# A change to a kernel

A Trainium2 kernel in raw Bass. Each change is traced through the code before it is run; then its result is given, and at the end why.

## The inputs

From the reference program:

~~~python
kernel_name = 'mk_hybrid_d1_jaxref_r8_379b2b'
~~~

The reference program's inputs, by name, type and shape:

~~~text
L0_attn_a_x: float32 [4, 512, 128]
L0_attn_a_Wq: float32 [128, 128]
L0_attn_a_Wk: float32 [128, 128]
L0_attn_a_Wv: float32 [128, 128]
L0_attn_a_Wo: float32 [128, 128]
L0_attn_a_bo: float32 [128]
L0_attn_b_A: float32 [256, 16]
L0_attn_b_Bm: float32 [256, 16]
L0_attn_b_Cm: float32 [16, 256]
L0_attn_b_Dv: float32 [256]
L0_attn_b_W_dt: float32 [256, 1]
L0_attn_b_conv_w: float32 [256, 1, 3]
L0_attn_b_W_in: float32 [512, 128]
L0_attn_b_W_out: float32 [128, 256]
L0_ffn_Wg: float32 [8, 128]
L0_ffn_bg: float32 [8]
L0_ffn_bias: float32 [8]
L0_ffn_W1: float32 [8, 512, 128]
L0_ffn_b1: float32 [8, 512]
L0_ffn_W2: float32 [8, 128, 512]
L0_ffn_b2: float32 [8, 128]
L0_ffn_Ws1: float32 [512, 128]
L0_ffn_bs1: float32 [512]
L0_ffn_Ws2: float32 [128, 512]
L0_ffn_bs2: float32 [128]
~~~

## The kernel

This version passes the check below. Parts that the changes do not touch are left out, as marked.

~~~python
from contextlib import ExitStack
import numpy as np
import concourse.bass as bass
from concourse import mybir
ALU = mybir.AluOpType
ACT = mybir.ActivationFunctionType
AX = mybir.AxisListType
F32 = mybir.dt.float32
F16 = mybir.dt.float16
I32 = mybir.dt.int32
BF16 = mybir.dt.bfloat16
P = 128
D = 128
B = 4
L = 512
TT = L // P
H = 16
HD = D // H
W2 = 64
MAX_AT = 6 * HD
E = 8
X = E + 1
F = 512
C = F // P
N = 16
ED = 256
# ... lines 27 to 30 left out
FFNS = 2
# ... lines 32 to 37 left out
PROBS = sum(L - P * j for j in range(TT))
# ... lines 39 to 48 left out
X_SCALE = 2.0 ** 12
# ... lines 50 to 58 left out
        after = n + 1 < PAIRS
# ... lines 60 to 74 left out
                      5: [("kT", a + 1, 0), ("qT", a + 1, 0)], 6: [("kT", a + 1, 1), ("qT", a + 1, 1)]}.get(p, [])
    return order + [("w", QUADS - 1), ("at", B - 1), ("wo", B - 1)]
# ... lines 77 to 84 stand in the diff
BASE_AT = ROW_AT + NT
# ... lines 86 to 92 stand in the diff
    def of_shared(r, b):
        return [("su", r, b, c) for c in range(C)]
# ... lines 95 to 130 left out
AT = {unit: i for i, unit in enumerate(bank_order())}
def bank_of(unit):
# ... lines 133 to 140 stand in the diff
                        cos_in, sin_in, ident_dram, neg_eye_in, mask_qk_in, mask_kq_in, out):
    with ExitStack() as ctx:
        def sb(name, shape, dt=F32):
            return ctx.enter_context(nc.sbuf_tensor(name, shape, dt))
        def sem(name):
            return ctx.enter_context(nc.semaphore(name))
        ps = ctx.enter_context(nc.psum_tensor("ps", [P, 8, 512], F32))
# ... lines 148 to 155 left out
        gate_rows = sb("gate_rows", [2, TT, E])
        a_mat = sb("a_mat", [P, 2, N])
        bm = sb("bm", [P, 2, N])
        cm = sb("cm", [N, ED])
# ... lines 160 to 167 stand in the diff
        ident16 = sb("ident16", [P, P], BF16)
        neg_eye = sb("neg_eye", [P, 2, P], BF16)
# ... lines 170 to 176 left out
        x_all = sb("x_all", [P, B, TT, D])
        bias_rows = sb("bias_rows", [P, F], BF16)
        grids = sb("grids", [P, GRIDS])
        counts = sb("counts", [P, 2, P], BF16)
        ident_f16 = sb("ident_f16", [P, P], F16)
        stats = sb("stats", [P, TT, 6])
        mean_sum = sb("mean_sum", [P, TT])
        mean_dif = sb("mean_dif", [P, TT])
        sq_sum = sb("sq_sum", [P, TT])
        mean = sb("mean", [P, TT])
        spacer = sb("spacer", [P, 1])
        var_eps = sb("var_eps", [P, TT])
# ... lines 189 to 191 left out
        qk_sb = sb("qk_sb", [P, TT, 2 * D])
        xout = qk_sb[:, 0:2, :].rearrange("p a (b d) -> p (a b) d", d=D)
        rope_c = sb("rope_c", [P, TT, 2 * D])
# ... lines 195 to 200 left out
        heads_arena = sb("heads_arena", [P, 8192])
# ... lines 202 to 204 left out
        probs = sb("probs", [P, 2, 2, PROBS])
# ... lines 206 to 218 left out
        two_rows = sb("two_rows", [P, TT, 2])
        row_sum = sb("row_sum", [P, TT])
        idx = sb("idx", [P, FFNS, B, TT, 2], I32)
        of_row = sb("of_row", [P, TT, 2, E])
        wts_raw = sb("wts_raw", [P, TT, 2])
        wts = sb("wts", [P, FFNS, B, TT, 2])
# ... lines 225 to 227 left out
        expert_of = sb("expert_of", [P, NT])
        tiles_past = sb("tiles_past", [P, NT])
        first_row = sb("first_row", [P, NT])
# ... lines 231 to 236 stand in the diff
        tops_part = sb("tops_part", [P, 2 * PIECES])
# ... lines 238 to 247 left out
        def part(t, at, shape, dt=F32):
            size = int(np.prod(shape)) * (1 if dt == F32 else 2) // (1 if dt == F32 else 4)
            names = " ".join("abcd"[:len(shape)])
# ... lines 251 to 274 stand in the diff
        diff = part(q_words, 2048, [2, L])
        decay, step = (q_words[0:N, 3072 + L * i:3072 + L * (i + 1)] for i in range(2))
        k_words = k_tok[:].rearrange("p t h w -> p (t h w)").bitcast(F32)
        u_in = k_words[0:N, 0:L]
# ... lines 279 to 292 stand in the diff
        consts_in = sem("consts_in")
        ident_in = sem("ident_in")
        ffn_in = sem("ffn_in")
        scan_in = sem("scan_in")
        pads_set = sem("pads_set")
# ... lines 298 to 318 left out
        bias_added = sem("bias_added")
# ... lines 320 to 326 stand in the diff
        rows_ready = sem("rows_ready")
        x16_ready = sem("x16_ready")
# ... lines 329 to 331 left out
        scattered = [sem(f"scattered{b}") for b in range(B)]
        map_ready = sem("map_ready")
        bias_ready = sem("bias_ready")
        own_high_ready = sem("own_high_ready")
        own_low_ready = sem("own_low_ready")
        xg_loaded = [sem(f"xg_loaded{i}") for i in range(XG)]
        high_t_ready = sem("high_t_ready")
        low_t_ready = sem("low_t_ready")
        y_stored = [sem(f"y_stored{i}") for i in range(YT)]
        gathered = [sem(f"gathered{i}") for i in range(2)]
        combined = sem("combined")
# ... lines 343 to 355 left out
                      (mask_kq, mask_kq_in), (wo, wo_in), (bo, bo_in)]
# ... lines 357 to 363 stand in the diff
        def whole_row(t):
            return t.rearrange("p e f -> p (e f)" if len(t.shape) == 3 else "p e c d -> p (e c d)")
# ... lines 366 to 378 left out
        def _(sp):
            sp.dma_start(x_all[:, 0], x_dram[0]).then_inc(x_loaded[0], 16)
            sp.dma_start(ident[:], ident_dram).then_inc(ident_in, 16)
            for dst, src in attn_loads:
                sp.dma_start(whole(dst), src).then_inc(consts_in, 16)
            sp.dma_start(x_all[:, 1], x_dram[1]).then_inc(x_loaded[1], 16)
            for dst, src in ffn_loads:
                sp.dma_start(whole(dst), src).then_inc(ffn_in, 16)
            for b in (2, 3):
# ... lines 388 to 418 stand in the diff
                sp.wait_ge(combined, B + b + 1)
                sp.dma_start(out_dram[b], x_all[:, b]).then_inc(out_stored, 16)
            sp.wait_ge(out_stored, 16 * B)
        @block.gpsimd
        def _(pool):
            def inverse_root(n):
# ... lines 425 to 431 stand in the diff
            nc.gpsimd.memset(q_tok[:].bitcast(I32), 0)
            nc.gpsimd.memset(k_tok[:].bitcast(I32), 0).then_inc(pads_set, 1)
            pool.wait_ge(pads_set, 2)
            nc.gpsimd.memset(k_tok[:, :, :, MAX_AT:MAX_AT + 2], -1.0).then_inc(pads_set, 1)
            nc.gpsimd.memset(v_tok[:], 0.0).then_inc(pads_set, 1)
            pool.wait_ge(pads_set, 4)
            nc.gpsimd.memset(v_tok[:, :, :, :, HD:HD + 1], 1.0).then_inc(pads_set, 1)
# ... lines 439 to 448 left out
            def link(ins):
                steps[0] += 1
                ins.then_inc(pool_step, 1)
                pool.wait_ge(pool_step, steps[0])
# ... lines 453 to 493 left out
            for a in range(1, B):
# ... lines 495 to 498 left out
                if a == 1:
                    pool.wait_ge(tops_found, 1)
                    nc.gpsimd.partition_all_reduce(bounds[:, 0:3], tops[:, 0:3], P,
                                                   bass.bass_isa.ReduceOp.max).then_inc(bounds_ready, 1)
            norms = [B]
            def next_root():
                inverse_root(norms[0])
# ... lines 506 to 566 stand in the diff
                if i >= 2:
                    scatter(1, i - 2)
# ... lines 569 to 576 stand in the diff
                act.wait_ge(slot_full[slot_of(unit)], filled(unit))
# ... lines 578 to 647 left out
            nc.scalar.copy(wa[:], ps[0:N, of, 0:1]).then_inc(bank_free[of], 1)
            of = take2(("sw",))
            nc.scalar.copy(step_w[:], ps[:, of, 0:STEP_AT + N]).then_inc(bank_free[of], 1)
            def tokens_T(r, b):
                g = r * B + b
                of = take2(("gx", r, b))
                if g >= 2:
                    act.wait_ge(x16_ready, g - 1)
                nc.scalar.copy(xnT2[:, b % 2, :], ps[:, of, :]).then_inc(bank_free[of], 1)
# ... lines 657 to 667 stand in the diff
                    of = take2(("su", r, b, c))
                    if c == 0 and g >= 1:
                        act.wait_ge(own_low_ready, 2 * g)
                    nc.scalar.activation(hid[:, c, :], ps[:, of, :], ACT.Gelu, bias=b1[:, E * C + c:E * C + c + 1],
                                         scale=up_back[:]).then_inc(bank_free[of], 1)
                    if c % 2 == 1:
                        act.wait_ge(bank_free[of], count_of(("su", r, b, c)))
                        act.wait_ge(bank_free[bank_of(("su", r, b, c - 1))], count_of(("su", r, b, c - 1)))
                        if g >= 1:
                            before = ("sd", (g - 1) // B, (g - 1) % B)
                            act.wait_ge(bank_full[bank_of(before)], count_of(before))
                        two = slice(c - 1, c + 1)
                        nc.scalar.activation(hid16[:, 0, two], hid[:, two], ACT.Identity,
                                             scale=hid_scale[:]).then_inc(own_high_ready, 1)
            def route_T(r, b):
                g = r * B + b
                of = take2(("rt", r, b))
                if g >= 1:
                    before = ("ba", (g - 1) // B, (g - 1) % B)
                    act.wait_ge(bank_full[bank_of(before)], count_of(before))
                nc.scalar.copy(routeT[:], ps[0:X, of, :]).then_inc(bank_free[of], 1)
            def tiles(r):
                for s in range(NT):
                    n = r * NT + s
                    of = take2(("up", r, s))
                    if n >= HT:
                        act.wait_ge(low_t_ready, n - HT + 1)
                    nc.scalar.activation(hid_t[:, n % HT, :], ps[:, of, :], ACT.Gelu, scale=up_back[:]).then_inc(bank_free[of], 1)
                    act.wait_ge(bank_free[of], count_of(("up", r, s)))
                    if n >= HT:
                        before = ("dn", (n - HT) // NT, (n - HT) % NT)
                        act.wait_ge(bank_full[bank_of(before)], count_of(before))
                    nc.scalar.activation(hid16_t[:, n % HT, 0, :], hid_t[:, n % HT, :], ACT.Identity,
                                         scale=hid_scale[:]).then_inc(high_t_ready, 1)
# ... lines 702 to 753 left out
        def _(pe):
# ... lines 755 to 923 left out
            def give2(unit):
                assert AT[unit] == given[0], unit
                given[0] += 1
                if AT[unit] >= BANKS:
                    pe.wait_ge(bank_free[bank_of(unit)], count_of(unit) - 1)
                return bank_of(unit)
            def read2(unit):
                pe.wait_ge(bank_free[bank_of(unit)], count_of(unit))
            def full(unit, mm):
                mm.then_inc(bank_full[bank_of(unit)], 1)
            to = give2(("wa",))
            for c in range(2):
                mm = pe.matmul(ps[0:N, to, 0:1], a_mat[:, c, :], wdt[:, c:c + 1], start=(c == 0), stop=(c == 1))
# ... lines 937 to 942 stand in the diff
            def tokens_T(r, b):
                g = r * B + b
                to = give2(("gx", r, b))
                for t in range(TT):
                    pe.wait_ge(xf_ready, g * TT + t + 1)
                    mm = pe.transpose(ps[:, to, t * P:(t + 1) * P], xf[:, b % 2, t, :], ident[:])
                full(("gx", r, b), mm)
# ... lines 950 to 955 stand in the diff
                    mm = pe.matmul(ps[:, to, t * E:(t + 1) * E], xnT2[:, b % 2, t * P:(t + 1) * P], wg[:], start=False,
# ... lines 957 to 999 left out
            def tiles(r):
                pe.wait_ge(map_ready, r + 1)
                pe.wait_ge(bias_ready, 1)
# ... lines 1003 to 1012 stand in the diff
                    to = give2(("up", r, s))
                    for c in range(C):
                        pe.matmul(ps[:, to, c * P:(c + 1) * P], bias_rows[:, c * P:(c + 1) * P],
                                  which[:, s:s + 1].broadcast_to([P, P]), start=(c == 0), stop=False, skip_group_check=True)
                    read2(("tr", r, s))
                    for c in range(C):
                        for w, v in PRODUCTS:
                            mm = pe.matmul(ps[:, to, c * P:(c + 1) * P],
                                           w1[:, w, bass.ds(expert[s], 1), c * P:(c + 1) * P].rearrange("p o f -> p (o f)"),
                                           xgT[:, (r * NT + s) % GT, v, :], start=False, stop=(v == 1), skip_group_check=True)
                    full(("up", r, s), mm)
                def down(s):
                    n = r * NT + s
                    to = give2(("dn", r, s))
                    pe.wait_ge(low_t_ready, n + 1)
                    for c in range(C):
                        for k, (w, v) in enumerate(PRODUCTS):
                            mm = pe.matmul(ps[:, to, 0:D], hid16_t[:, n % HT, v, c * P:(c + 1) * P],
                                           w2[:, w, bass.ds(expert[s], 1), c, :].rearrange("p o d -> p (o d)"),
                                           start=(c == 0 and k == 0), stop=(c == C - 1 and k == 2))
                    full(("dn", r, s), mm)
                for k in range(NT + LAG):
                    if k < NT:
                        turn(k)
                    if 1 <= k <= NT:
                        up(k - 1)
                    if k >= LAG:
                        down(k - LAG)
# ... lines 1041 to 1045 left out
                full(("sx", b), mm)
            def scan_project(b):
# ... lines 1048 to 1054 stand in the diff
                for name, k in (("xs", 2), ("xc", 0)):
                    for c in range(2):
# ... lines 1057 to 1108 left out
        def _(dve):
            class Links:
                def __init__(self, semaphore):
                    self.semaphore, self.n = semaphore, 0
                def __call__(self, ins):
                    self.n += 1
                    ins.then_inc(self.semaphore, 1)
                    dve.wait_ge(self.semaphore, self.n)
            pre_link = Links(pre_step)
            core_link = Links(core_step)
            post_link = Links(post_step)
# ... lines 1120 to 1126 stand in the diff
                mean_e, sq_e, mean_o, sq_o = (stats[:, :, i] for i in (1, 2, 4, 5))
                nc.vector.tensor_tensor(mean_sum[:], mean_e, mean_o, ALU.add)
# ... lines 1129 to 1136 stand in the diff
                for t in range(TT):
                    nc.vector.tensor_scalar(to[:, t, :], src[:, t, :], mean[:, t:t + 1], rstd[:, t:t + 1],
                                            ALU.subtract, ALU.mult).then_inc(ready, 1)
            def rope_first():
                of = take(("qk", 0))
                even, odd = slice(0, HD, 2), slice(1, HD, 2)
                for t in range(TT):
# ... lines 1144 to 1150 left out
                    for to, part in ((even, odd), (odd, even)):
                        ins = nc.vector.tensor_tensor(s_to[:, :, :, to], qk[:, :, :, part], all_heads(sin, to), ALU.mult)
# ... lines 1153 to 1310 left out
            def tokens(r, b):
                g = r * B + b
                if g >= 2:
                    before = ("gx", (g - 2) // B, (g - 2) % B)
                    dve.wait_ge(bank_full[bank_of(before)], count_of(before))
                    dve.wait_ge(rows_ready, g - 1)
                next_apply(x_all[:, b], xf[:, b % 2], xf_ready)
            def tokens_split(r, b):
                g = r * B + b
                dve.wait_ge(bank_free[bank_of(("gx", r, b))], count_of(("gx", r, b)))
# ... lines 1321 to 1329 stand in the diff
                dve.wait_ge(bank_free[bank_of(("gg", r, b))], count_of(("gg", r, b)))
                for t in range(TT):
                    ins = nc.vector.max(best[:, t, :], sc[:, t, :])
# ... lines 1333 to 1335 left out
                for t in range(TT):
                    ins = nc.vector.match_replace(left[:, t, :], taken[:, t, :], sc[:, t, :], -2.0)
                post_link(ins)
                if g >= 1:
                    for name in ("gr", "rt"):
                        before = (name, (g - 1) // B, (g - 1) % B)
# ... lines 1342 to 1346 left out
            def place(r, b):
# ... lines 1348 to 1352 left out
                post_link(nc.vector.tensor_tensor(rows_of[:], earlier[:, 0:TT], filled_rows[:].unsqueeze(1).broadcast_to([P, TT, E]),
                                                  ALU.add))
                nc.vector.tensor_tensor(filled_rows[:], earlier[:, TT], filled_rows[:], ALU.add).then_inc(bank_free[of], 1)
                post_link(nc.vector.tensor_tensor(rows_of[:], rows_of[:], sel[:], ALU.mult))
# ... lines 1357 to 1362 stand in the diff
                post_link(nc.vector.tensor_tensor(of_row[:], of_row[:], route[:, :, 0:E].unsqueeze(2).broadcast_to([P, TT, 2, E]),
                                                  ALU.mult))
                post_link(nc.vector.tensor_reduce(wts_raw[:], of_row[:], AX.X, ALU.add))
                post_link(nc.vector.tensor_scalar(wts[:, r, b], wts_raw[:], down_back[:], None, ALU.mult))
            def map_tiles(r):
                dve.wait_ge(bank_free[bank_of(("gr", r, B - 1))], count_of(("gr", r, B - 1)))
# ... lines 1369 to 1375 left out
                post_link(nc.vector.tensor_reduce(expert_of[:], past[:], AX.X, ALU.add))
                post_link(nc.vector.tensor_tensor(past[:], past[:], tiles_of[:].unsqueeze(1).broadcast_to([P, NT, E]), ALU.mult))
                post_link(nc.vector.tensor_reduce(tiles_past[:], past[:], AX.X, ALU.add))
# ... lines 1379 to 1384 stand in the diff
            def shared_low(r, b):
                g = r * B + b
                for half in range(2):
                    two = slice(2 * half, 2 * half + 2)
                    dve.wait_ge(own_high_ready, g * 2 + half + 1)
                    nc.vector.scalar_tensor_tensor(hid16[:, 1, two], hid[:, two], hid_scale[:], hid16[:, 0, two], ALU.mult,
                                                   ALU.subtract).then_inc(own_low_ready, 1)
            def shared_add(r, b):
# ... lines 1393 to 1398 left out
                nc.vector.tensor_tensor(x_flat, ps[:, of, :], x_flat, ALU.add).then_inc(bank_free[of], 1)
                dve.wait_ge(bank_free[of], count_of(("ba", r, b)))
            def tiles(r):
                def turned(s):
                    n = r * NT + s
                    of = take2(("tr", r, s))
                    if n >= GT:
                        before = ("up", (n - GT) // NT, (n - GT) % NT)
# ... lines 1407 to 1423 stand in the diff
                    if 1 <= k - 1 <= NT:
                        low(k - 2)
                    if k >= LAG:
# ... lines 1427 to 1436 stand in the diff
                ins.then_inc(combined, 1)
                dve.wait_ge(combined, r * B + b + 1)
            def scan_apply(b):
                if b >= 2:
                    dve.wait_ge(residual_ready, b - 1)
                    dve.wait_ge(bank_full[bank_of(("sx", b - 2))], count_of(("sx", b - 2)))
# ... lines 1443 to 1454 left out
            def scan_conv(b):
                for c in range(2):
                    dve.wait_ge(centre_ready, b * 2 + c + 1)
                    ins = nc.vector.scalar_tensor_tensor(xcv[:, b % 2, c, 1:L], ps[:, bank_of(("xc", b, c)), 0:L - 1], conv[:, c, 0:1],
                                                         xcv[:, b % 2, c, 1:L], ALU.mult, ALU.add)
                post_link(ins)
                for c in range(2):
                    of = bank_of(("xc", b, c))
                    ins = nc.vector.scalar_tensor_tensor(xcv[:, b % 2, c, 0:L - 1], ps[:, of, 1:L], conv[:, c, 2:3],
                                                         xcv[:, b % 2, c, 0:L - 1], ALU.mult, ALU.add).then_inc(bank_free[of], 1)
            def scan_y(b):
# ... lines 1466 to 1474 left out
                for c in range(2):
                    dve.wait_ge(bank_free[bank_of(("xc", b, c))], count_of(("xc", b, c)))
                    ins = nc.vector.tensor_tensor(diff[:, c, :], xcv[:, b % 2, c, :], y[:, c, :], ALU.subtract)
                ins.then_inc(diff_ready, 1)
                dve.wait_ge(diff_ready, b + 1)
            def scan_z(b):
                for c in range(2):
                    dve.wait_ge(gate_ready, b * 2 + c + 1)
                    post_link(nc.vector.tensor_tensor(diff[:, c, :], diff[:, c, :], gate[:, c, :], ALU.mult))
                    if b >= 1:
                        dve.wait_ge(bank_full[bank_of(("mo", b - 1))], count_of(("mo", b - 1)))
                    nc.vector.tensor_tensor(z[:, c, :], diff[:, c, :], y[:, c, :], ALU.add).then_inc(z_ready, 1)
            def scan_add(b):
                of = take2(("mo", b))
                dve.wait_ge(residual_ready, b + 1)
                x_flat = x_all[:, b].rearrange("p t d -> p (t d)")
                nc.vector.tensor_tensor(x_flat, ps[:, of, :], x_flat, ALU.add).then_inc(bank_free[of], 1)
# ... lines 1492 to 1500 stand in the diff
                    place(0, i - 1)
# ... lines 1502 to 1509 left out
            for i in range(B + 2):
# ... lines 1511 to 1527 left out
                if i >= 2:
# ... lines 1529 to 1535 stand in the diff
                    tokens(1, i - 1)
# ... lines 1537 to 1540 left out
def shape_constants():
# ... lines 1542 to 1545 left out
    scale = np.array([1.0 / HD, 1.0])[:, None]
# ... lines 1547 to 1549 left out
    def halves(a):
        return np.tile(a.reshape(2, W2, P).transpose(1, 0, 2), (2, 1, 1)).astype(mybir.dt.np(BF16))
    later = np.arange(P)[None, :] > np.arange(P)[:, None]
    rows = np.arange(P)
    grids = np.zeros((P, GRIDS), np.float32)
    grids[:, 0:TILES_OF] = P * np.arange(TILES_OF)
    grids[:, S_AT:S_AT + NT] = np.arange(NT)
    grids[:, ROW_AT:ROW_AT + NT] = P * np.arange(NT)
    grids[:, BASE_AT:BASE_AT + E] = B * L * np.arange(E)
# ... lines 1559 to 1564 stand in the diff
        "neg_eye": halves(NEG_ROOT * np.eye(P)),
        "mask_qk": halves(-NEG_ROOT * later), "mask_kq": halves(-NEG_ROOT * later.T),
    }
def kernel(**inputs):
# ... lines 1569 to 1575 left out
    arrays = {
# ... lines 1577 to 1595 left out
        "b1e": np.tile(a["L0_ffn_b1"], (3, 1)),
# ... lines 1597 to 1608 left out
~~~

## The check

Each version is built for the chip and then run in the instruction-level simulator with its race detector on. The run must end, and the outputs must be finite and agree with the reference within bounds. A version can fail by a data race, a semaphore race, a deadlock, NaN or inf, wrong values, a read of memory that it has not written, or a refusal by the build. The simulator fills memory that was never written with NaN and refuses most reads of bytes that still belong to an earlier tile. The race detector takes semaphore waits and drains, with what follows from them, as order. Queue order serves between TensorE's matmuls and transposes, except in the row-tile case below; on another engine it does not order a compute instruction's write after an earlier compute instruction's read, whatever the distance. It also counts as data races, when nothing orders them, two engines on one PSUM bank and 32-partition quadrant, reads included; two matmuls from different row tiles of one tiling mode into one bank and quadrant; and two Pool instructions in which different Q7 cores both read or both write the same 16 partitions, the cores being counted from each operand's start partition. A wait on an engine's compute instruction covers its earlier compute instructions. Most reads of SBUF or PSUM bytes last written under another tensor's name are refused, padding included.

## Change 1, to the kernel above

~~~diff
--- before.py
+++ after.py
@@ -77,8 +77,10 @@
 TURN = {unit: i for i, unit in enumerate(ring_order())}
 NT = 2 * B * L // P + E - 1
 ROWS = 17 * 1024
+ROW = 2 * D + 4
+RESULTS = 2 * B * L + 4 * P
 TILES_OF = B * L // P
-XG, GT, HT, YT = 4, 3, 3, 4
+XG, GT, HT, YT = 7, 3, 3, 4
 LAG = 3
 S_AT = TILES_OF
 ROW_AT = S_AT + NT
@@ -86,7 +88,9 @@
 ONES_AT = BASE_AT + E
 MOD_AT = ONES_AT + E
 PART_AT = MOD_AT + 1
-GRIDS = PART_AT + 3
+TOK_AT = PART_AT + 3
+FILL_AT = TOK_AT + B * TT
+GRIDS = FILL_AT + ROW
 BANKS = 8
 def bank_order():
     order = [("wa",), ("sw",)]
@@ -133,8 +137,6 @@
     return AT[unit] % BANKS
 def count_of(unit):
     return AT[unit] // BANKS + 1
-def uses(r, s, of, n):
-    return r * len(range(s % of, n, of)) + s // of + 1
 def hybrid_block_kernel(nc, x_in, wqkv_in, wo_in, bo_in, w1_in, b1_in, w2_in, b2_in, wg_in, gate_rows_in,
                         a_in, bm_in, cm_in, dv_in, wdt_in, conv_in, win_in, win_rows_in, wout_in, b1e_in, grids_in,
                         counts_in,
@@ -160,8 +162,6 @@
         dv = sb("dv", [P, 2])
         wdt = sb("wdt", [P, 2])
         conv = sb("conv", [P, 2, K])
-        win_rows = sb("win_rows", [P, 2, D])
-        wout = sb("wout", [P, 2, D])
         cos = sb("cos", [P, TT, 2, HD])
         sin = sb("sin", [P, TT, 2, HD])
         ident = sb("ident", [P, P])
@@ -231,6 +231,8 @@
         which = sb("which", [P, NT], BF16)
         tile_expert = sb("tile_expert", [P, NT], I32)
         tile_row = sb("tile_row", [P, NT], I32)
+        list_end = sb("list_end", [P, NT])
+        goes_to = sb("goes_to", [P, YT], I32)
         arena = sb("arena", [P, 2 * X * F])
         w1_raw = arena[:, 0:X * F].rearrange("p (e f) -> p e f", e=X)
         w2_raw = arena[:, X * F:2 * X * F].rearrange("p (e c d) -> p e c d", e=X, c=C)
@@ -251,24 +253,24 @@
             sizes = dict(zip("abcd", shape))
             flat = t[:, at:at + size]
             return (flat if dt == F32 else flat.bitcast(dt)).rearrange(f"p ({names}) -> p {names}", **sizes)
+        probs_words = probs[:].rearrange("p a b c -> p (a b c)")
         xf = part(heads_arena, 0, [2, TT, D])
         xnT2 = part(heads_arena, 1024, [2, L])
-        xrow = part(heads_arena, 2048, [2, TT, 2, D], F16)
+        xrow = part(probs_words, 3584, [2, TT, ROW], F16)
+        xrow_words = probs_words[:, 3584:3584 + TT * ROW].rearrange("p (a t w) -> p a t w", a=2, t=TT)
         x16T = part(heads_arena, 3072, [2, 2, L], F16)
         xsf = part(heads_arena, 4096, [2, TT, D])
         xsT = part(heads_arena, 5120, [2, L])
         xs = part(heads_arena, 6144, [2, 2, L])
         hid = part(arena, 0, [C, L])
         hid16 = part(arena, 2048, [2, C, L], F16)
-        yg = part(arena, 4096, [2, 2, TT, D])
-        xg = part(arena, 6144, [XG, 2 * D], F16)
+        yg = part(arena, 4096, [2, TT, 2, D])
         xgT = part(arena, 6656, [GT, 2, P], F16)
         hid_t = part(arena, 7040, [HT, F])
         y_t = part(arena, 8576, [YT, D])
-        probs_words = probs[:].rearrange("p a b c -> p (a b c)")
         xcv = part(probs_words, 0, [2, 2, L])
         hid16_t = part(probs_words, 2048, [HT, 2, F], F16)
-        bias_tmp = probs_words[:, 3584:5120]
+        bias_tmp = heads_arena[:, 2048:3072]
         q_words = q_tok[:].rearrange("p a t h w -> p (a t h w)").bitcast(F32)
         y = part(q_words, 0, [2, L])
         gate = part(q_words, 1024, [2, L])
@@ -279,14 +281,18 @@
         state = k_words[0:N, L:3 * L].rearrange("p (a l) -> p a l", a=2)
         bias_parts = k_words[:, 3 * L:4 * L].bitcast(BF16).rearrange("p (a f) -> p a f", a=2)
         win = rope_c[:].rearrange("p t d -> p (t d)")[:, 0:2 * ED]
+        win_rows, wout = (rope_c[:].rearrange("p t d -> p (t d)")[:, i:i + 2 * D].rearrange("p (c d) -> p c d", c=2)
+                          for i in (2 * ED, 2 * ED + 2 * D))
         b1e = rope_s[:].rearrange("p t d -> p (t d)")[0:3 * E, 0:F]
         v_words = v_tok[:].rearrange("p a t h w -> p (a t h w)")
+        qk_words = qk_sb[:].rearrange("p t d -> p (t d)")
         z = part(v_words, 0, [2, L])
-        xf_scaled = part(v_words, 1024, [TT, D])
+        xg = part(qk_words, 0, [XG, ROW], F16)
+        xg_words = qk_words[:, 0:XG * ROW // 2].rearrange("p (a w) -> p a w", a=XG)
         over = part(v_words, 1536, [E, TILES_OF])
         past = part(v_words, 1536 + E * TILES_OF, [NT, E])
-        rows_dram = nc.dram_tensor("rows_dram", [ROWS, 2 * D], F16, kind="Internal")
-        y_dram = nc.dram_tensor("y_dram", [ROWS, D], F32, kind="Internal")
+        rows_dram = [nc.dram_tensor(f"rows_dram{r}", [ROWS, ROW], F16, kind="Internal") for r in range(FFNS)]
+        y_dram = nc.dram_tensor("y_dram", [RESULTS, D], F32, kind="Internal")
         slot_full = [sem(f"slot_full{s}") for s in range(RING)]
         slot_free = [sem(f"slot_free{s}") for s in range(RING)]
         x_loaded = [sem(f"x_loaded{b}") for b in range(B)]
@@ -320,7 +326,8 @@
         bank_full = [sem(f"bank_full{i}") for i in range(BANKS)]
         bank_free = [sem(f"bank_free{i}") for i in range(BANKS)]
         late_in = sem("late_in")
-        zero_set = sem("zero_set")
+        goes_to_ready = sem("goes_to_ready")
+        scale_rows_ready = sem("scale_rows_ready")
         zeroed = sem("zeroed")
         post_step = sem("post_step")
         xf_ready = sem("xf_ready")
@@ -357,7 +364,7 @@
         ffn_loads = [(wg, wg_in), (gate_rows, gate_rows_in), (w1_raw, w1_in),
                      (b1, b1_in), (w2_raw, w2_in), (b2, b2_in), (grids, grids_in), (counts, counts_in)]
         scan_loads = [(a_mat, a_in), (bm, bm_in), (cm, cm_in), (dv, dv_in), (wdt, wdt_in), (conv, conv_in),
-                      (win_rows, win_rows_in), (wout, wout_in)]
+                      ]
         block = ctx.enter_context(nc.Block())
         def whole(t):
             return t[:] if not isinstance(t, bass.AP) else t
@@ -388,31 +395,33 @@
                 sp.dma_start(x_all[:, b], x_dram[b]).then_inc(x_loaded[b], 16)
             for dst, src in scan_loads:
                 sp.dma_start(whole(dst), src).then_inc(scan_in, 16)
-            sp.wait_ge(zero_set, 1)
-            for dram, zeros in ((rows_dram, bias_rows[:].bitcast(F16)), (y_dram, bias_rows[:].bitcast(F32))):
-                sp.dma_start(dram.ap().rearrange("(n p k) d -> p n (k d)", p=P, k=2),
-                             zeros.unsqueeze(1).broadcast_to([P, ROWS // (2 * P), zeros.shape[1]])).then_inc(zeroed, 16)
+            sp.wait_ge(ffn_in, 16 * len(ffn_loads))
+            fill = grids[:, FILL_AT:FILL_AT + ROW].bitcast(F16)
+            for r in range(FFNS):
+                sp.dma_start(rows_dram[r].ap().rearrange("(n p k) d -> p n (k d)", p=P, k=2),
+                             fill.unsqueeze(1).broadcast_to([P, ROWS // (2 * P), 2 * ROW])).then_inc(zeroed, 16)
             sp.wait_ge(slot_free[slot_of(("wo", B - 1))], filled(("wo", B - 1)))
             sp.dma_start(win, win_in).then_inc(late_in, 16)
+            sp.dma_start(win_rows, win_rows_in).then_inc(late_in, 16)
+            sp.dma_start(wout, wout_in).then_inc(late_in, 16)
             sp.dma_start(b1e, b1e_in).then_inc(late_in, 16)
             def tiles(r):
-                def load(s):
-                    sp.wait_ge(bank_full[bank_of(("tr", r, s - XG))], count_of(("tr", r, s - XG))) if s >= XG else None
-                    row = sp.value_load(tile_row[0:1, s:s + 1], min_val=0, max_val=ROWS - P)
-                    sp.dma_start(xg[:, s % XG, :], rows_dram.ap()[bass.ds(row, P), :]).then_inc(xg_loaded[s % XG], 16)
-                def store(s):
-                    sp.wait_ge(bank_free[bank_of(("dn", r, s))], count_of(("dn", r, s)))
-                    row = sp.value_load(tile_row[0:1, s:s + 1], min_val=0, max_val=ROWS - P)
-                    sp.dma_start(y_dram.ap()[bass.ds(row, P), :], y_t[:, s % YT, :]).then_inc(y_stored[s % YT], 16)
                 sp.wait_ge(map_ready, r + 1)
                 for b in range(B):
                     sp.wait_ge(scattered[b], 16 * 2 * TT * (r + 1))
-                for s in range(XG):
-                    load(s)
                 for s in range(NT):
-                    if s + XG < NT:
-                        load(s + XG)
-                    store(s)
+                    n = r * NT + s
+                    if n >= XG:
+                        sp.wait_ge(goes_to_ready, n - XG + 1)
+                    row = sp.value_load(tile_row[0:1, s:s + 1], min_val=0, max_val=ROWS - P)
+                    sp.dma_start(xg[:, n % XG, :], rows_dram[r].ap()[bass.ds(row, P), :]).then_inc(xg_loaded[n % XG], 16)
+                for q in range(YT):
+                    sp.wait_ge(y_stored[q], 16 * len(range(q, (r + 1) * NT, YT)))
+                for b in range(B):
+                    if (r, b) >= (0, 2):
+                        sp.wait_ge(combined, r * B + b - 1)
+                    sp.dma_start(yg[:, b % 2], y_dram.ap()[2 * L * b:2 * L * (b + 1), :].rearrange("(t p k) d -> p t k d", t=TT, k=2)
+                                 ).then_inc(gathered[b % 2], 16)
             tiles(0)
             tiles(1)
             for b in range(B):
@@ -425,7 +434,7 @@
                 pool.wait_ge(var_ready, n + 1)
                 nc.gpsimd.tensor_tensor(rstd[:], var_eps[:], minus_half[:], ALU.pow).then_inc(rstd_ready, 1)
             nc.gpsimd.memset(minus_half[:], -0.5).then_inc(pads_set, 1)
-            nc.gpsimd.memset(bias_rows[:].bitcast(I32), 0).then_inc(zero_set, 1)
+            nc.gpsimd.memset(bias_rows[:].bitcast(I32), 0)
             nc.gpsimd.memset(ones[:], 1.0)
             pool.wait_ge(pads_set, 1)
             inverse_root(0)
@@ -506,61 +515,57 @@
                 norms[0] += 1
             def bias_table():
                 pool.wait_ge(scales_ready, 1)
-                pool.wait_ge(late_in, 32)
-                pool.wait_ge(zeroed, 32)
+                pool.wait_ge(late_in, 64)
                 rows = slice(0, 3 * E)
-                scaled, rest, part = (bias_tmp[rows, i * F:(i + 1) * F] for i in range(3))
+                scaled, rest = (bias_tmp[rows, i * F:(i + 1) * F] for i in range(2))
                 high, low = bias_parts[rows, 0, :], bias_parts[rows, 1, :]
                 link(nc.gpsimd.tensor_scalar(scaled, b1e, up_scale[rows], X_SCALE, ALU.mult, ALU.mult))
                 link(nc.gpsimd.tensor_copy(high, scaled))
                 link(nc.gpsimd.tensor_tensor(rest, scaled, high, ALU.subtract))
                 link(nc.gpsimd.tensor_copy(low, rest))
                 link(nc.gpsimd.tensor_tensor(rest, rest, low, ALU.subtract))
-                nc.gpsimd.tensor_scalar(part, high, grids[rows, PART_AT:PART_AT + 1], None, ALU.mult)
+                link(nc.gpsimd.tensor_scalar(rest, rest, grids[rows, PART_AT + 2:PART_AT + 3], None, ALU.mult))
                 link(nc.gpsimd.tensor_scalar(scaled, low, grids[rows, PART_AT + 1:PART_AT + 2], None, ALU.mult))
-                link(nc.gpsimd.tensor_tensor(part, part, scaled, ALU.add))
-                link(nc.gpsimd.tensor_scalar(rest, rest, grids[rows, PART_AT + 2:PART_AT + 3], None, ALU.mult))
-                nc.gpsimd.tensor_tensor(bias_rows[rows, :], part, rest, ALU.add).then_inc(bias_ready, 1)
+                link(nc.gpsimd.tensor_tensor(rest, rest, scaled, ALU.add))
+                link(nc.gpsimd.tensor_scalar(scaled, high, grids[rows, PART_AT:PART_AT + 1], None, ALU.mult))
+                nc.gpsimd.tensor_tensor(bias_rows[rows, :], rest, scaled, ALU.add).then_inc(bias_ready, 1)
             def split_rows(r, b):
                 g = r * B + b
                 pool.wait_ge(xf_ready, TT * (g + 1))
                 if g >= 2:
                     pool.wait_ge(scattered[(b - 2) % B], 16 * 2 * TT * ((g - 2) // B + 1))
-                high, low = (xrow[:, b % 2, :, k, :] for k in range(2))
-                link(nc.gpsimd.tensor_scalar(high, xf[:, b % 2], X_SCALE, None, ALU.mult))
-                link(nc.gpsimd.tensor_scalar(xf_scaled[:], xf[:, b % 2], X_SCALE, None, ALU.mult))
-                nc.gpsimd.tensor_tensor(low, xf_scaled[:], high, ALU.subtract).then_inc(rows_ready, 1)
+                high, low = (xrow[:, b % 2, :, k * D:(k + 1) * D] for k in range(2))
+                link(nc.gpsimd.tensor_copy(high, xf[:, b % 2]))
+                nc.gpsimd.tensor_tensor(low, xf[:, b % 2], high, ALU.subtract).then_inc(rows_ready, 1)
             def scatter(r, b):
                 g = r * B + b
                 pool.wait_ge(idx_ready, g + 1)
                 pool.wait_ge(rows_ready, g + 1)
                 for t in range(TT):
                     for k in range(2):
-                        nc.gpsimd.indirect_dma_start(rows_dram.ap(), bass.IndirectOffsetOnAxis(ap=idx[:, r, b, t, k:k + 1], axis=0),
-                                                     xrow[:, b % 2, t].rearrange("p k d -> p (k d)"), None).then_inc(scattered[b], 16)
-            def gather(r, b):
-                if b == 0:
-                    for q in range(YT):
-                        pool.wait_ge(y_stored[q], 16 * (r + 1) * len(range(q, NT, YT)))
-                if (r, b) >= (0, 2):
-                    pool.wait_ge(combined, r * B + b - 1)
-                for k in range(2):
-                    for t in range(TT):
-                        nc.gpsimd.indirect_dma_start(yg[:, b % 2, k, t, :], None, y_dram.ap(),
-                                                     bass.IndirectOffsetOnAxis(ap=idx[:, r, b, t, k:k + 1], axis=0)
-                                                     ).then_inc(gathered[b % 2], 16)
+                        nc.gpsimd.indirect_dma_start(rows_dram[r].ap(), bass.IndirectOffsetOnAxis(ap=idx[:, r, b, t, k:k + 1], axis=0),
+                                                     xrow[:, b % 2, t, :], None).then_inc(scattered[b], 16)
+            def tiles(r):
+                for s in range(NT):
+                    n = r * NT + s
+                    pool.wait_ge(goes_to_ready, n + 1)
+                    pool.wait_ge(bank_free[bank_of(("dn", r, s))], count_of(("dn", r, s)))
+                    nc.gpsimd.indirect_dma_start(y_dram.ap(), bass.IndirectOffsetOnAxis(ap=goes_to[:, n % YT:n % YT + 1], axis=0),
+                                                 y_t[:, n % YT, :], None).then_inc(y_stored[n % YT], 16)
             for i in range(B + 1):
                 if i < B:
                     next_root()
-                if i == 0:
-                    bias_table()
                 if i < B:
                     split_rows(0, i)
+                if i == 1:
+                    pool.wait_ge(zeroed, 32)
                 if i >= 1:
                     scatter(0, i - 1)
+                if i == 1:
+                    bias_table()
+            tiles(0)
             for i in range(B + 2):
                 if i < B:
-                    gather(0, i)
                     next_root()
                     pool.wait_ge(xsf_ready, TT * (i + 1))
                     nc.gpsimd.tensor_tensor(x_all[:, i], x_all[:, i], xsf[:, i % 2], ALU.add).then_inc(residual_ready, 1)
@@ -569,8 +574,7 @@
                 if 1 <= i <= B:
                     next_root()
                     split_rows(1, i - 1)
-            for b in range(B):
-                gather(1, b)
+            tiles(1)
         @block.scalar
         def _(act):
             def take(unit):
@@ -657,11 +661,10 @@
             def gates(r, b):
                 g = r * B + b
                 of = take2(("gg", r, b))
-                act.wait_ge(pads_set, 6)
                 if g >= 2:
                     act.wait_ge(route_ready, g - 1)
                 nc.scalar.activation(score[:, b % 2, :, 0:E], ps[:, of, 0:TT * E].rearrange("p (t e) -> p t e", t=TT),
-                                     ACT.Sigmoid).then_inc(bank_free[of], 1)
+                                     ACT.Sigmoid, scale=1.0 / X_SCALE).then_inc(bank_free[of], 1)
             def shared_hidden(r, b):
                 g = r * B + b
                 for c in range(C):
@@ -937,6 +940,7 @@
             full(("wa",), mm)
             to = give2(("sw",))
             pe.wait_ge(wb_ready, 1)
+            pe.wait_ge(late_in, 64)
             for c in range(2):
                 mm = pe.matmul(ps[:, to, 0:STEP_AT + N], win_rows[:, c, :], step_inner[:, c, :], start=(c == 0), stop=(c == 1))
             full(("sw",), mm)
@@ -950,6 +954,7 @@
             def gates(r, b):
                 to = give2(("gg", r, b))
                 read2(("gx", r, b))
+                pe.wait_ge(scale_rows_ready, 1)
                 pe.matmul(ps[:, to, 0:TT * E], ones[:], gate_rows[:].rearrange("r t e -> r (t e)"), start=True,
                           stop=False, skip_group_check=True)
                 for t in range(TT):
@@ -1003,10 +1008,11 @@
                 expert = {}
                 def turn(s):
                     to = give2(("tr", r, s))
-                    pe.wait_ge(xg_loaded[s % XG], 16 * uses(r, s, XG, NT))
+                    n = r * NT + s
+                    pe.wait_ge(xg_loaded[n % XG], 16 * (n // XG + 1))
                     half = ps[:, to, 0:P].bitcast(F16)
                     for v in range(2):
-                        mm = pe.transpose(half[:, v * P:(v + 1) * P], xg[:, s % XG, v * D:(v + 1) * D], ident_f16[:])
+                        mm = pe.transpose(half[:, v * P:(v + 1) * P], xg[:, n % XG, v * D:(v + 1) * D], ident_f16[:])
                     full(("tr", r, s), mm)
                 def up(s):
                     expert[s] = pe.value_load(tile_expert[0:1, s:s + 1], min_val=0, max_val=E)
@@ -1048,7 +1054,7 @@
                 to = give2(("dt", b))
                 read2(("sx", b))
                 read2(("wa",))
-                pe.wait_ge(late_in, 32)
+                pe.wait_ge(late_in, 64)
                 read2(("sw",))
                 mm = pe.matmul(ps[0:STEP_AT + N, to, :], step_w[:], xsT[:, b % 2, :], start=True, stop=True)
                 full(("dt", b), mm)
@@ -1120,7 +1126,7 @@
             def take(unit):
                 dve.wait_ge(slot_full[slot_of(unit)], filled(unit))
                 return bank(unit)
-            def norm_stats(src, link):
+            def norm_stats(src, link, scale=1.0):
                 for t in range(TT):
                     ins = nc.vector.bn_stats(stats[:, t, :], src[:, t, :])
                 link(ins)
@@ -1129,8 +1135,8 @@
                 nc.vector.tensor_tensor(mean_dif[:], mean_e, mean_o, ALU.subtract)
                 link(nc.vector.scalar_tensor_tensor(sq_sum[:], sq_e, D * EPS, sq_o, ALU.add, ALU.add))
                 nc.vector.tensor_scalar(mean[:], mean_sum[:], 0.5, None, ALU.mult)
-                link(nc.vector.scalar_tensor_tensor(mean_dif[:], mean_dif[:], 0.25, mean_dif[:], ALU.mult, ALU.mult))
-                nc.vector.scalar_tensor_tensor(var_eps[:], sq_sum[:], 1.0 / D, mean_dif[:], ALU.mult,
+                link(nc.vector.scalar_tensor_tensor(mean_dif[:], mean_dif[:], 0.25 / scale ** 2, mean_dif[:], ALU.mult, ALU.mult))
+                nc.vector.scalar_tensor_tensor(var_eps[:], sq_sum[:], 1.0 / (D * scale ** 2), mean_dif[:], ALU.mult,
                                                ALU.add).then_inc(var_ready, 1)
             def norm_apply(n, src, to, ready):
                 dve.wait_ge(rstd_ready, n + 1)
@@ -1321,9 +1327,9 @@
                 if g >= 2:
                     before = ("su", (g - 2) // B, (g - 2) % B, C - 1)
                     dve.wait_ge(bank_full[bank_of(before)], count_of(before))
-                post_link(nc.vector.tensor_scalar(x16T[:, b % 2, 0, :], xnT2[:, b % 2, :], X_SCALE, None, ALU.mult))
-                nc.vector.scalar_tensor_tensor(x16T[:, b % 2, 1, :], xnT2[:, b % 2, :], X_SCALE, x16T[:, b % 2, 0, :],
-                                               ALU.mult, ALU.subtract).then_inc(x16_ready, 1)
+                post_link(nc.vector.tensor_copy(x16T[:, b % 2, 0, :], xnT2[:, b % 2, :]))
+                nc.vector.tensor_tensor(x16T[:, b % 2, 1, :], xnT2[:, b % 2, :], x16T[:, b % 2, 0, :],
+                                        ALU.subtract).then_inc(x16_ready, 1)
             def choose(r, b):
                 g = r * B + b
                 sc = score[:, b % 2]
@@ -1357,6 +1363,10 @@
                 nc.vector.tensor_reduce(two_rows[:, :, 1], rows_of[:], AX.X, ALU.max)
                 post_link(nc.vector.tensor_reduce(row_sum[:], rows_of[:], AX.X, ALU.add))
                 post_link(nc.vector.tensor_tensor(two_rows[:, :, 0], row_sum[:], two_rows[:, :, 1], ALU.subtract))
+                if g >= 2:
+                    dve.wait_ge(scattered[(b - 2) % B], 16 * 2 * TT * ((g - 2) // B + 1))
+                nc.vector.tensor_copy(xrow_words[:, b % 2, :, D], two_rows[:, :, 1])
+                nc.vector.tensor_copy(xrow_words[:, b % 2, :, D + 1], grids[:, TOK_AT + b * TT:TOK_AT + (b + 1) * TT])
                 nc.vector.tensor_copy(idx[:, r, b], two_rows[:]).then_inc(idx_ready, 1)
                 post_link(nc.vector.tensor_tensor(of_row[:], rows_of[:].unsqueeze(2).broadcast_to([P, TT, 2, E]),
                                                   two_rows[:].unsqueeze(3).broadcast_to([P, TT, 2, E]), ALU.is_equal))
@@ -1379,6 +1389,7 @@
                 post_link(nc.vector.scalar_tensor_tensor(first_row[:], expert_of[:], float(B * L), grids[:, ROW_AT:ROW_AT + NT],
                                                          ALU.mult, ALU.add))
                 post_link(nc.vector.scalar_tensor_tensor(first_row[:], tiles_past[:], -float(P), first_row[:], ALU.mult, ALU.add))
+                nc.vector.tensor_scalar(list_end[:], expert_of[:], float(B * L), float(B * L), ALU.mult, ALU.add)
                 nc.vector.tensor_scalar(which[:], expert_of[:], grids[:, MOD_AT:MOD_AT + 1], None, ALU.is_equal)
                 nc.vector.tensor_copy(tile_expert[:], expert_of[:])
                 nc.vector.tensor_copy(tile_row[:], first_row[:]).then_inc(map_ready, 1)
@@ -1407,17 +1418,21 @@
                         dve.wait_ge(bank_full[bank_of(before)], count_of(before))
                     nc.vector.tensor_copy(xgT[:, n % GT].rearrange("p v s -> p (v s)"),
                                           ps[:, of, 0:P].bitcast(F16)).then_inc(bank_free[of], 1)
+                    if n >= YT:
+                        dve.wait_ge(y_stored[n % YT], 16 * (n // YT))
+                    nc.vector.scalar_tensor_tensor(goes_to[:, n % YT:n % YT + 1], xg_words[:, n % XG, D:D + 1], list_end[:, s:s + 1],
+                                                   xg_words[:, n % XG, D + 1:D + 2], ALU.is_lt, ALU.add).then_inc(goes_to_ready, 1)
                 def low(s):
                     n = r * NT + s
                     dve.wait_ge(high_t_ready, n + 1)
                     nc.vector.scalar_tensor_tensor(hid16_t[:, n % HT, 1, :], hid_t[:, n % HT, :], hid_scale[:],
                                                    hid16_t[:, n % HT, 0, :], ALU.mult, ALU.subtract).then_inc(low_t_ready, 1)
                 def results(s):
+                    n = r * NT + s
                     of = take2(("dn", r, s))
-                    if r * NT + s >= YT:
-                        if s >= YT or r == 1:
-                            dve.wait_ge(y_stored[s % YT], 16 * (uses(r, s, YT, NT) - 1))
-                    nc.vector.tensor_copy(y_t[:, s % YT, :], ps[:, of, 0:D]).then_inc(bank_free[of], 1)
+                    if n >= YT:
+                        dve.wait_ge(y_stored[n % YT], 16 * (n // YT))
+                    nc.vector.tensor_copy(y_t[:, n % YT, :], ps[:, of, 0:D]).then_inc(bank_free[of], 1)
                 for k in range(NT + LAG):
                     if k < NT:
                         turned(k)
@@ -1427,10 +1442,10 @@
                         results(k - LAG)
             def combine(r, b):
                 x = x_all[:, b]
-                dve.wait_ge(gathered[b % 2], 16 * 2 * TT * (r * B // 2 + b // 2 + 1))
+                dve.wait_ge(gathered[b % 2], 16 * (r * B // 2 + b // 2 + 1))
                 for k in range(2):
                     for t in range(TT):
-                        ins = nc.vector.scalar_tensor_tensor(x[:, t, :], yg[:, b % 2, k, t, :], wts[:, r, b, t, k:k + 1], x[:, t, :],
+                        ins = nc.vector.scalar_tensor_tensor(x[:, t, :], yg[:, b % 2, t, k, :], wts[:, r, b, t, k:k + 1], x[:, t, :],
                                                              ALU.mult, ALU.add)
                     if k == 0:
                         post_link(ins)
@@ -1492,9 +1507,11 @@
                 dve.wait_ge(bank_free[of], count_of(("mo", b)))
             dve.wait_ge(slot_free[slot_of(("wo", B - 1))], filled(("wo", B - 1)))
             dve.wait_ge(scales_ready, 1)
+            dve.wait_ge(pads_set, 6)
+            nc.vector.tensor_scalar(gate_rows[:], gate_rows[:], X_SCALE, None, ALU.mult).then_inc(scale_rows_ready, 1)
             for i in range(B + 1):
                 if i < B:
-                    norm_stats(x_all[:, i], post_link)
+                    norm_stats(x_all[:, i], post_link, X_SCALE)
                     tokens(0, i)
                 if i >= 1:
                     choose(0, i - 1)
@@ -1529,7 +1546,7 @@
                     shared_low(1, i - 2)
                 if 1 <= i <= B:
                     scan_add(i - 1)
-                    norm_stats(x_all[:, i - 1], post_link)
+                    norm_stats(x_all[:, i - 1], post_link, X_SCALE)
                 if i >= 2:
                     shared_add(1, i - 2)
                 if 1 <= i <= B:
@@ -1559,6 +1576,9 @@
     grids[:, ONES_AT:ONES_AT + E] = 1.0
     grids[:, MOD_AT] = np.where(rows < 3 * E, rows % E, -1)
     grids[:, PART_AT:PART_AT + 3] = rows[:, None] // E == np.arange(3)[None, :]
+    grids[:, TOK_AT:TOK_AT + B * TT] = 2 * (rows[:, None] + P * np.arange(B * TT))
+    for k in range(2):
+        grids[:, FILL_AT + k * ROW // 2 + D + 1] = 2 * B * L + 4 * rows + 2 * k
     return {
         "grids": grids, "counts": np.stack([later, np.ones((P, P))], 1).astype(mybir.dt.np(BF16)),
         "cos": table(cos), "sin": table(sin), "ident": np.eye(P, dtype=np.float32),
~~~

### Trace

1. The hunks, in the diff's order.
   - Constants: `ROW` = 260 f16, `RESULTS` = 4608, `XG` = 7, and new `grids` columns at `TOK_AT` and `FILL_AT`. `uses` goes.
   - Buffers: `win_rows` and `wout` become views of `rope_c`. `list_end` and `goes_to` are new. `xrow` moves to `probs`, `xg` to `qk_sb`, and `bias_tmp` to `heads_arena`. `yg` is re-laid. `rows_dram` is split per round, and `y_dram` is now indexed by token.
   - Semaphores: `goes_to_ready` and `scale_rows_ready` replace `zero_set`. `late_in` now reaches 64.
   - SP: the fill of `rows_dram`, three late loads in place of part of `scan_loads`, tile loads, and plain loads of `yg`.
   - Pool: a reordered `bias_table`, unscaled `split_rows`, and an indirect result scatter in place of `gather`.
   - ACT and PE: gate scale, waits on `late_in` and `scale_rows_ready`, and `xg` slots by n.
   - DVE: scaled norm, row and token words in `xrow`, `list_end`, `goes_to`, and waits on `y_stored` by n.
   - Host: contents of the new `grids` columns.

2. Space and views. Added are 276 + 39 + 4 words (1276 bytes), against 2048 bytes removed, so the total shrinks. `xrow` takes 2·4·260/2 = 1040 words, 3584..4624, inside the 2·2·1280 = 5120 of `probs`, after `hid16_t` (2048..3584). `xg` takes 7·130 = 910 of the 1024 words of `qk_sb`. `win_rows` and `wout` take words 512..1024 of `rope_c`, which has 1024. `bias_tmp` uses two 512-word pieces in 2048..3072, vacated by `xrow`. All of these fit.

3. Scale. `var_eps` is divided by 4096², so `rstd` is 4096 times larger and `xf` carries the scale once applied by `X_SCALE`. `gate_rows` is multiplied by the same factor and the sigmoid undoes it. High and low halves keep their meaning. The scan's `norm_stats` keeps the default, as far as printed. PE waits `scale_rows_ready` before reading `gate_rows`. ACT's lost wait on `pads_set` is covered: DVE waits 6 before that increment, and ACT follows PE's gate matmul.

4. Late loads. They are issued after `slot_free[... ("wo", B - 1)]`, as `win` was. PE waits 64 before the `sw` matmul, and four DMAs give 64. Pool's `bias_table` waits 64 as well. The `scan_in` wait counts stand in left-out lines.

5. Fill. The pattern `(n p k) d` with k = 2 needs 520 f16 per partition, and `fill` is 260 words, so it matches. The word at k·130 + 129 is 4096 + 4p + 2k, and word 128 is 0. Two DMAs give `zeroed` 32, and Pool waits 32 before the first scatter, so every row is written before it is loaded.

6. Meaning of `goes_to`. It is (word 128 < `list_end`) + word 129. Word 128 holds the larger of a token's two rows. For the smaller row's expert that word is at or past `list_end`, giving 2·token + 0. For the larger row's expert it gives 2·token + 1. This matches `idx` k = 0, 1 and the view `(t p k)`. A fill row gives 4096 + 4p + 2k + 1, at most 4607, in bounds. Within one tile the 128 consecutive rows are distinct modulo 256, so no index repeats inside one DMA.

7. `xrow` words. DVE writes them in `place`, waiting on `scattered` for g − 2, and the later `idx` copy increments `idx_ready`, which Pool awaits. Does the f32 row number, carried as f16, matter? A row at or above 8192 with its low five bits set has a low half that reads as f16 infinity. Only copies move it, and the transposes read the first 256 halves. DVE reads it as F32, so the arithmetic is unaffected.

8. `xg` reuse. SP's load n waits `goes_to_ready` ≥ n − 6. That increment comes from DVE after it took the `tr` bank, which follows PE's transposes, so both readers are covered. PE's count 16·(n//7 + 1) fits one load per slot use. `list_end` is written before `map_ready`, PE waits for that before `turn`, and DVE's first `goes_to` waits on PE, so the read is ordered.

9. Gathered load. SP waits all of `y_stored`: for r = 0, q = 0 the count is 16·10 for n = 0, 4, ..., 36. Loads of one `yg` half wait `combined` two batches back. `combine` waits 16·(r·2 + b//2 + 1), one DMA per use. Round 1's scatters come after the round 0 gathers through `gathered`, which DVE awaits in `combine` before it raises round 1's `goes_to_ready`. No fault here.

10. Deadlock question. `turned(k)` waits for scatter k − 4, which needs `results(k − 4)`, done in DVE's iteration k − 1. At n = 39 it needs scatter 35, finished from round 0. This closes.

11. Do the result scatters of different tiles write the same `y_dram` rows? Real rows are unique, but a spare row depends only on row modulo 256. Two fill tiles an even number of tiles apart therefore name the same 128 spare rows. Pool issues `nc.gpsimd.indirect_dma_start(y_dram.ap(), ...)` with no wait on the previous `y_stored`. The Trainium skill's DMA page says two DMAs through one engine or queue are not ordered; the completion semaphore orders them.

12. Is there order by another route? `results(n)` at k = n + 3 follows `turned(n + 3)`, which waits `y_stored` of scatter n − 1. Pool's scatter n waits `bank_free` of `dn`, so for most n the scatters are serial. For example, scatter 10 follows `turned(13)`, which waits for scatter 9.

13. Last trips, NT = 39. The last `turned` is k = 38, which waits scatter 34. `results(35)` runs at k = 38, so scatter 35 follows 34. `results(36)`, `(37)` and `(38)` run at k = 39..41 with no `turned`, and wait only for scatters 32, 33 and 34. Scatters 35, 36, 37 and 38 are thus unordered among themselves.

14. Do those four collide? Tiles total 32 plus padding/128. Eight lists with about half a tile of padding each give about 36, leaving about three wholly empty tiles with first rows 16384, 16512, 16640. The first and third have the same row modulo 256, so 36 and 38 both write spare rows 4097, 4099, ..., 4351. With two empty tiles (37 and 38), a partly filled tile 36 shares parity with one of them and its padding collides. Only a near-full count, leaving almost no empty tile, avoids an overlap. The values are never read, yet these are two unordered writes to the same DRAM bytes.

15. Weighing. Values, space, waits and slots close. The one fault is the tail of the result scatters: spare rows are written twice by DMAs that nothing orders. It depends on the token counts, and on the detector resolving the indirect destinations, which the printed lines do not settle. The infinity bit patterns of step 7 rank far below. The forecast is a data race on `y_dram`, with a pass still quite possible.

Verdict before the run: it fails with a data race (chance of passing: 45 in 100).

### Result

The version produced NaN or inf.

~~~text
NonfiniteError: probs has 2 nonfinite elements, 0.006009615384615385%
~~~

## Trying a fix

The message counts 2 nonfinite elements in `probs`, 0.006009615384615385% of 33280. That is 128 · 260, one F16 source `xrow[:, b % 2, t, :]` of the scatter. Step 7 sees the infinity patterns but passes them as mere copies; the DMA's source is checked as F16. The changed line that copies `two_rows[:, :, 1]` into word D sets it off: for rows 8192 to 16383 the low five bits of the row land in bits 14..10 of the low half, and all ones there is an F16 infinity or NaN. Token and fill words stay below 8192, where bit 10 is zero. A repair must carry a number whose halves are finite in every later copy too. Subtracting 8192 from both the row and `list_end` keeps the comparison and bounds the magnitude by 8192.

~~~diff
--- before.py
+++ after.py
@@ -1366,5 +1366,5 @@
                 if g >= 2:
                     dve.wait_ge(scattered[(b - 2) % B], 16 * 2 * TT * ((g - 2) // B + 1))
-                nc.vector.tensor_copy(xrow_words[:, b % 2, :, D], two_rows[:, :, 1])
+                nc.vector.tensor_scalar(xrow_words[:, b % 2, :, D], two_rows[:, :, 1], -float(B * L * E // 2), None, ALU.add)
                 nc.vector.tensor_copy(xrow_words[:, b % 2, :, D + 1], grids[:, TOK_AT + b * TT:TOK_AT + (b + 1) * TT])
                 nc.vector.tensor_copy(idx[:, r, b], two_rows[:]).then_inc(idx_ready, 1)
@@ -1390,5 +1390,5 @@
                                                          ALU.mult, ALU.add))
                 post_link(nc.vector.scalar_tensor_tensor(first_row[:], tiles_past[:], -float(P), first_row[:], ALU.mult, ALU.add))
-                nc.vector.tensor_scalar(list_end[:], expert_of[:], float(B * L), float(B * L), ALU.mult, ALU.add)
+                nc.vector.tensor_scalar(list_end[:], expert_of[:], float(B * L), float(B * L - B * L * E // 2), ALU.mult, ALU.add)
                 nc.vector.tensor_scalar(which[:], expert_of[:], grids[:, MOD_AT:MOD_AT + 1], None, ALU.is_equal)
                 nc.vector.tensor_copy(tile_expert[:], expert_of[:])
~~~

Rows 0 to 16383 become -8192 to 8191, exact in F32; bit 10 of each word is zero, so the low half is finite too. Real rows compare as before. A fill word 0 now gives an offset of 0 or 1 by expert, still distinct within a tile and at most 4607. No wait or space changes. The main risk is the hidden one of steps 13 and 14: the last result scatters may overlap on spare rows unordered. Chance of passing: 62 in 100.

The patched version failed with a data race.

~~~text
RaceCondition: Single-core race (core 0)
WRITE(y_dram) without proper synchronization with prior op WRITE(y_dram) that updates y_stored0 to 160, but this WRITE only waited on y_stored0 >= 144. Both are SDMA packets (numbered per (queue, engine) ring, over the whole run, in the order their producers registered them): prior is packet #68 on SWDGE queue 0 (qPoolDynamic) engine 3; current is packet #69 on SWDGE queue 0 (qPoolDynamic) engine 3: same ring (engine 3), but no packet from #68 up to (not including) #69 carries DMB or WB, and a bit on the later packet itself orders nothing before it. Remedy: DMB or WB on the earlier packet (or  [cut]
[cut]
~~~

### A second try, on top of the first

The nonfinite halves are gone; the run now shows the second fault, which the first one hid and steps 11 to 14 foresaw. The message, cut after its remedy begins, names two writes of `y_dram`. The prior one brings `y_stored0` to 160 = 16 · 10, so it is the tenth use of slot 0, scatter n = 36. The current one, a later result scatter on the same queue, had only `y_stored0` >= 144 behind it, scatter 32. Spare rows repeat modulo 256, so tiles 36 and 38 can name the same ones, and one ring does not order write after write. The loop of Pool's `tiles`, which waits for `goes_to_ready` and `bank_free` alone, sets it off once `turned` has run out. Each scatter must wait for its predecessor's full increment; Pool's loop is the one place that covers every pair.

~~~diff
--- before.py
+++ after.py
@@ -550,4 +550,6 @@
                     n = r * NT + s
                     pool.wait_ge(goes_to_ready, n + 1)
+                    if n >= 1:
+                        pool.wait_ge(y_stored[(n - 1) % YT], 16 * ((n - 1) // YT + 1))
                     pool.wait_ge(bank_free[bank_of(("dn", r, s))], count_of(("dn", r, s)))
                     nc.gpsimd.indirect_dma_start(y_dram.ap(), bass.IndirectOffsetOnAxis(ap=goes_to[:, n % YT:n % YT + 1], axis=0),
~~~

Scatter n now follows scatter n - 1 in both rounds, so by the chain no two result scatters are in flight together. The count 16 · ((n - 1) // YT + 1) is what the predecessor brings its slot to, and it has already been issued, so no deadlock arises. The slot's next increment comes after the wait. The remaining risk is another hidden fault in round 1 or in the final values. Chance of passing: 84 in 100.

The patched version passed the check.

The pass confirms that both faults are closed in the simulator (the patched version was not run on a chip). The wait cures the race and gives up the overlap of each round's last result scatters.

"must wait for its predecessor's full increment" is too wide: only scatters that share spare rows need it. Pool's loop is not "the one place" either: the same wait in DVE's `results`, before the copy into `y_t`, would order each scatter after its predecessor through `bank_free`. In the first try, "infinity or NaN" is only infinity, since the low ten bits are zero. Its "must" is also too strict: copies of the same bytes typed as integers may pass too.

## Why change 1 failed

The first message names no instruction. Its size and the later runs bear out that the simulator tests a DMA's F16 source for non-finite values. Before the change `xrow` held only real halves, all finite.

A chip would not be harmed by those patterns: by the Trainium skill's DMA page the default operation is a memcpy and a cast needs differing dtypes, and both sides were F16. The first patch therefore only satisfies the simulator's check; the comparison gives the same result for every real row.

The second fault's rule is that a write after an earlier write is not ordered, even within one ring; a wait on the earlier DMA's completion semaphore orders it. Before the change each result tile went to its own rows of `y_dram`. The shared spare rows start at 4096, and the loads of `yg` read only rows 0 to 4095, so this race could not change an output. The message does not name the later scatter, but its packet #69 comes right after the prior's #68 on the same ring, so it is scatter 37, the next that Pool issues.

The trace in hindsight. Step 7 met the first cause and closed it wrongly with "Only copies move it". The assumption was that a copy escapes the finiteness test. Half of the eight lists of 2048 rows lie above 8191, and word 128 holds the larger of a token's two rows, so such rows were to be expected in nearly any slice of 128 tokens.

Step 15 then ranked the patterns "far below" a tail race in `y_dram`, although the row scatters run long before any result is stored. Its "The one fault" is false for the same reason: there were two. Steps 11 to 14 were right about that race: it showed as soon as the first fault was gone, and the patched version passed once each result scatter waited for the one before. Step 1 also miscounts: two late loads, of `win_rows` and `wout`, leave `scan_loads`, not three.

To carry over. When FP32 or integer words ride inside a 16-bit float buffer, work out what their halves read as at the largest values, and check the dtype of every DMA operand that carries them: the simulator here rejects a non-finite pattern even in a plain copy. Where padding rows can share a destination, check the last trips of the loop too, since a wait that comes from a later trip is missing there.
